# A change to a kernel

A Trainium2 kernel in Tile for eight cores. Each change is traced through the code before it is run; then its result is given, and at the end why.

## The inputs

From the reference program:

~~~python
kernel_name = 'mk_seq_postln_d1_jaxref_r4_962933'
~~~

The reference program's inputs, by name, type and shape, before any split over the cores:

~~~text
L0_attn_x: bfloat16 [1, 4096, 256]
L0_attn_Wqkv: bfloat16 [256, 768]
L0_attn_bqkv: bfloat16 [768]
L0_attn_gamma_q: bfloat16 [256]
L0_attn_beta_q: bfloat16 [256]
L0_attn_gamma_k: bfloat16 [256]
L0_attn_beta_k: bfloat16 [256]
L0_attn_Wo: bfloat16 [256, 256]
L0_attn_bo: bfloat16 [256]
L0_ffn_sg_w: bfloat16 [512, 256]
L0_ffn_su_w: bfloat16 [512, 256]
L0_ffn_sd_w: bfloat16 [256, 512]
L0_ffn_router_w: bfloat16 [8, 256]
L0_ffn_routing_bias: bfloat16 [8]
L0_ffn_wg: bfloat16 [8, 512, 256]
L0_ffn_wu: bfloat16 [8, 512, 256]
L0_ffn_wd: bfloat16 [8, 256, 512]
~~~

## The kernel

This version passes the check below.

~~~python
import ml_dtypes
import numpy as np
import concourse.bass as bass
import concourse.tile as tile
from concourse import mybir
BF = mybir.dt.bfloat16
F32 = mybir.dt.float32
ACTF = mybir.ActivationFunctionType
OP = mybir.AluOpType
RANKS = ("core_a", "core_b", "hbm")
P = 128
NT = 4
H = 16
D = 16
G = D + 1
WSH = 384
WEX = 3072
def input_shard_spec():
    return {
        "L0_attn_x": (None, RANKS, None),
        "L0_ffn_sg_w": (RANKS, None),
        "L0_ffn_su_w": (RANKS, None),
        "L0_ffn_sd_w": (RANKS, None),
        "L0_ffn_wg": (RANKS, None, None),
        "L0_ffn_wu": (RANKS, None, None),
        "L0_ffn_wd": (RANKS, None, None),
    }
def _const_table():
    p = np.arange(P)[:, None]
    m = np.arange(P)[None, :]
    cols = {}
    cols["ident"] = (p == m)
    cols["causal"] = (p <= m)
    cols["strict"] = (p < m)
    cols["ones"] = np.ones((P, P))
    cols["fold"] = (p % 16 == m % 16)
    cols["row0"] = (p == 0) & (m >= 0)
    cols["block"] = np.repeat((p // 16 == np.arange(8)[None, :])[:, :, None], G, 2).reshape(P, 8 * G)
    offs, parts, at = {}, [], 0
    for k, v in cols.items():
        offs[k] = (at, v.shape[1])
        at += v.shape[1]
        parts.append(np.asarray(v, np.float32))
    return np.concatenate(parts, 1).astype(ml_dtypes.bfloat16), offs
def _rank_table():
    r = np.arange(8)[:, None, None]
    p = np.arange(P)[None, :, None]
    m = np.arange(P)[None, None, :]
    return ((p % 16 == m % 16) & (p // 16 < r)).astype(ml_dtypes.bfloat16).reshape(8 * P, P)
def kernel(tc: tile.TileContext, ins: dict, outs: list) -> None:
    nc = tc.nc
    out = outs[0]
    x = ins["L0_attn_x"]
    pid = nc.partition_id()
    tab, offs = _const_table()
    ctab = nc.inline_tensor(tab, name="ctab")
    rtab = nc.inline_tensor(_rank_table(), name="rtab")
    par = np.stack([(np.arange(P) // 16) % 2 == 0, (np.arange(P) // 16) % 2 == 1], 1).astype(np.float32)
    ptab = nc.inline_tensor(par, name="ptab")
    V, S, T, GP = nc.vector, nc.scalar, nc.tensor, nc.gpsimd
    import contextlib
    with contextlib.ExitStack() as st:
        cst = st.enter_context(tc.sbuf_pool(name="cst", bufs=1))
        wk = st.enter_context(tc.sbuf_pool(name="wk", bufs=2))
        psA = st.enter_context(tc.psum_pool(name="psA", bufs=4))
        psB = st.enter_context(tc.psum_pool(name="psB", bufs=4))
        def ct(shape, dt, name):
            return cst.tile(shape, dt, name=name)
        xs = ct([P, NT, 256], BF, "xs")
        wqkv = ct([P, 2, 768], BF, "wqkv")
        C = ct([P, tab.shape[1]], BF, "C")
        nc.sync.dma_start(out=xs[:], in_=x[0].rearrange("(b p) c -> p b c", p=P))
        nc.scalar.dma_start(out=C[:], in_=ctab[:, :])
        nc.sync.dma_start(out=wqkv[:], in_=ins["L0_attn_Wqkv"][:, :].rearrange("(h p) n -> p h n", p=P))
        pq = ct([P, 2], F32, "parq")
        nc.scalar.dma_start(out=pq[:], in_=ptab[:, :])
        bq = ct([P, 768], BF, "bq")
        V.memset(bq[:], 0.0)
        nc.scalar.dma_start(out=bq[0:1, :], in_=ins["L0_attn_bqkv"][:].unsqueeze(0))
        gq = ct([P, 4, 2], BF, "gq")
        for i, n in enumerate(["gamma_q", "beta_q"]):
            nc.scalar.dma_start(
                out=gq[:, i, :],
                in_=ins["L0_attn_" + n][:].rearrange("(h p) -> p h", p=P),
                allow_slow_non_contiguous=True,
            )
        gk = ct([P, 2, 256], BF, "gk")
        for i, n in enumerate(["gamma_k", "beta_k"]):
            nc.scalar.dma_start(out=gk[:, i, :], in_=ins["L0_attn_" + n][:].partition_broadcast(P))
        wgn = ct([P, 4, 256], BF, "wgn")
        wun = ct([P, 4, 256], BF, "wun")
        wdn = ct([P, 2, 512], BF, "wdn")
        nc.sync.dma_start(out=wgn[:], in_=ins["L0_ffn_wg"][0].rearrange("(b p) c -> p b c", p=P))
        nc.sync.dma_start(out=wun[:], in_=ins["L0_ffn_wu"][0].rearrange("(b p) c -> p b c", p=P))
        nc.sync.dma_start(out=wdn[:], in_=ins["L0_ffn_wd"][0].rearrange("(b p) c -> p b c", p=P))
        sgu = ct([P, 256], BF, "sgu")
        nc.sync.dma_start(out=sgu[0:64, :], in_=ins["L0_ffn_sg_w"][:, :])
        nc.sync.dma_start(out=sgu[64:128, :], in_=ins["L0_ffn_su_w"][:, :])
        sdn = ct([32, 512], BF, "sdn")
        nc.sync.dma_start(out=sdn[:], in_=ins["L0_ffn_sd_w"][:, :])
        wo = ct([P, 2, 256], BF, "wo")
        nc.sync.dma_start(out=wo[:], in_=ins["L0_attn_Wo"][:, :].rearrange("(h p) n -> p h n", p=P))
        bo = ct([P, 256], BF, "bo")
        V.memset(bo[:], 0.0)
        nc.sync.dma_start(out=bo[0:1, :], in_=ins["L0_attn_bo"][:].unsqueeze(0))
        rwn = ct([8, 256], BF, "rwn")
        nc.sync.dma_start(out=rwn[:], in_=ins["L0_ffn_router_w"][:, :])
        rbb = ct([P, 8], BF, "rbb")
        nc.sync.dma_start(out=rbb[:], in_=ins["L0_ffn_routing_bias"][:].partition_broadcast(P))
        rm = ct([P, P], BF, "rm")
        nc.sync.dma_start(out=rm[:], in_=rtab[bass.ds(pid * P, P), :])
        def cc_(k):
            a, n = offs[k]
            return C[:, a : a + n]
        ident = cc_("ident")
        s16 = ct([16, 2 * 8 * G], BF, "s16")
        sall = ct([P, 2 * 8 * G], BF, "sall")
        wmine = ct([P, WEX + WSH], BF, "wmine")
        wall = ct([P, 8, WEX + WSH], BF, "wall")
        ymine = ct([P, NT, 256], BF, "ymine")
        yall = ct([P, 8, NT, 256], BF, "yall")
        cc = st.enter_context(
            tc.collective(
                replica_groups=[list(range(8))],
                shared_outs=[sall[:], wall[:], yall[:]],
                sems=3,
            )
        )
        sem_s, sem_w, sem_y = cc.sems
        xT = ct([P, 2, 512], BF, "xT")
        for hf in range(2):
            tp = psB.tile([P, 512], BF, name="tp", tag="b")
            for tb in range(NT):
                T.transpose(tp[:, tb * P : (tb + 1) * P], xs[:, tb, hf * P : (hf + 1) * P], ident)
            if hf == 0:
                V.tensor_copy(xT[:, hf, :], tp[:])
            else:
                S.copy(xT[:, hf, :], tp[:])
        vaug = ct([P, NT, H, G], BF, "vaug")
        V.memset(vaug[:], 1.0)
        qn = ct([P, NT, 256], BF, "qn")
        kn = ct([P, NT, 256], BF, "kn")
        for tb in range(NT):
            ts = slice(tb * P, (tb + 1) * P)
            qk = psA.tile([P, 512], F32, name="qk", tag="a")
            T.matmul(qk[:], cc_("row0"), bq[:, 0:512], start=True, stop=False)
            T.matmul(qk[:], xT[:, 0, ts], wqkv[:, 0, 0:512], start=False, stop=False)
            T.matmul(qk[:], xT[:, 1, ts], wqkv[:, 1, 0:512], start=False, stop=True)
            vp = psB.tile([P, 256], F32, name="vp", tag="b")
            T.matmul(vp[:], cc_("row0"), bq[:, 512:768], start=True, stop=False)
            T.matmul(vp[:], xT[:, 0, ts], wqkv[:, 0, 512:768], start=False, stop=False)
            T.matmul(vp[:], xT[:, 1, ts], wqkv[:, 1, 512:768], start=False, stop=True)
            S.copy(vaug[:, tb, :, 0:D], vp[:].rearrange("p (h g) -> p h g", h=H))
            bs = wk.tile([P, 2, 6], F32, name="bs")
            mv = wk.tile([P, 2, 2], F32, name="mv")
            for i in range(2):
                V.bn_stats(bs[:, i, :], qk[:, i * 256 : (i + 1) * 256])
                V.bn_aggr(mv[:, i, :], bs[:, i, :])
            rs = wk.tile([P, 2], F32, name="rs")
            S.activation(rs[:], mv[:, :, 1], ACTF.Sqrt, scale=256.0 / 255.0)
            V.tensor_scalar(rs[:], rs[:], 1e-6, None, OP.add)
            V.reciprocal(rs[:], rs[:])
            nm = wk.tile([P, 2], F32, name="nm")
            V.scalar_tensor_tensor(nm[:], mv[:, :, 0], -1.0, rs[:], OP.mult, OP.mult)
            S.activation(qn[:, tb, :], qk[:, 0:256], ACTF.Identity, bias=nm[:, 0:1], scale=rs[:, 0:1])
            V.tensor_scalar(kn[:, tb, :], qk[:, 256:512], mv[:, 1, 0:1], rs[:, 1:2], OP.subtract, OP.mult)
            V.tensor_tensor(kn[:, tb, :], kn[:, tb, :], gk[:, 0, :], OP.mult)
            V.tensor_tensor(kn[:, tb, :], kn[:, tb, :], gk[:, 1, :], OP.add)
            V.tensor_tensor(kn[:, tb, :], kn[:, tb, :], kn[:, tb, :], OP.mult)
        kvl = ct([P, NT, 2, 8 * G], BF, "kvl")
        kvp = [psA.tile([P, 8 * G], F32, name="kvp", tag="a") for _ in range(2)]
        for tb in range(NT):
            for hf in range(2):
                T.matmul(
                    kvp[hf][:],
                    kn[:, tb, hf * P : (hf + 1) * P],
                    vaug[:, tb, hf * 8 : hf * 8 + 8, :],
                    start=tb == 0,
                    stop=tb == NT - 1,
                    skip_group_check=True,
                )
                V.tensor_tensor(kvl[:, tb, hf, :], kvp[hf][:], cc_("block"), OP.mult)
        sp = psB.tile([P, 2 * 8 * G], F32, name="sp", tag="b")
        T.matmul(sp[:], cc_("fold"), kvl[:, NT - 1, :, :], start=True, stop=True)
        V.tensor_copy(s16[:], sp[0:16, :])
        inc = cc.remote_dma_broadcast_einops(sall[:], s16[:], remote_sem=sem_s, repeat="R f c -> S (R f) c")
        cc.wait_inc(sem_s, inc, acquire=[sall[:]])
        pieces = []
        for src, base in ((wgn, 0), (wun, 1024)):
            for hf in range(2):
                pieces.append((base + hf * 512, [(src[:, b, hf * P : (hf + 1) * P]) for b in range(4)]))
        for bb in range(2):
            pieces.append((2048 + bb * 512, [wdn[:, j, (2 * bb + i) * P : (2 * bb + i + 1) * P] for i in range(2) for j in range(2)]))
        pieces.append((WEX, [sgu[:, 0:P], sgu[:, P:256]]))
        for n, (base, srcs) in enumerate(pieces):
            tp = psB.tile([P, 512], BF, name="wtp", tag="b")
            for i, s in enumerate(srcs):
                T.transpose(tp[:, i * P : (i + 1) * P], s, ident)
            w = len(srcs) * P
            if n % 2 == 0:
                V.tensor_copy(wmine[:, base : base + w], tp[:, 0:w])
            else:
                S.copy(wmine[:, base : base + w], tp[:, 0:w])
        tp = psB.tile([P, 128], BF, name="wtp2", tag="b")
        for b in range(4):
            T.transpose(tp[:, b * 32 : (b + 1) * 32], sdn[:, b * P : (b + 1) * P], ident[0:32, 0:32])
        V.tensor_copy(wmine[:, WEX + 256 : WEX + 384], tp[:])
        inc = cc.remote_dma_broadcast_einops(wall[:], wmine[:], remote_sem=sem_w, repeat="R p f -> S p R f")
        cc.wait_inc(sem_w, inc, acquire=[wall[:]])
        ab = ct([P, 2, 2, 2], F32, "ab")
        for pr in range(2):
            for i in range(2):
                V.tensor_scalar(ab[:, pr, i, :], gq[:, i, :], pq[:, pr : pr + 1], None, OP.mult)
        qT = ct([P, 2, 2, 512], BF, "qT")
        kT = ct([P, 2, 512], BF, "kT")
        for hf in range(2):
            tp = psB.tile([P, 512], BF, name="tp", tag="b")
            for tb in range(NT):
                T.transpose(tp[:, tb * P : (tb + 1) * P], qn[:, tb, hf * P : (hf + 1) * P], ident)
            for pr in range(2):
                S.activation(
                    qT[:, pr, hf, :], tp[:], ACTF.Square, bias=ab[:, pr, 1, hf : hf + 1], scale=ab[:, pr, 0, hf : hf + 1]
                )
            tp = psB.tile([P, 512], BF, name="tp", tag="b")
            for tb in range(NT):
                T.transpose(tp[:, tb * P : (tb + 1) * P], kn[:, tb, hf * P : (hf + 1) * P], ident)
            V.tensor_copy(kT[:, hf, :], tp[:])
        ops = []
        causal4 = cc_("causal").unsqueeze(1).to_broadcast([P, 4, P])
        for tb in range(NT):
            ts = slice(tb * P, (tb + 1) * P)
            pT = wk.tile([P, H, P], BF, name="pT")
            for j in range(4):
                sc = psA.tile([P, 4, P], F32, name="sc", tag="a")
                rows = slice(32 * j, 32 * j + 32)
                for n in range(4):
                    hf, pr = n // 2, n % 2
                    T.matmul(sc[:, n, :], kT[rows, hf, ts], qT[rows, pr, hf, ts], start=True, stop=True)
                V.tensor_tensor(pT[:, 4 * j : 4 * j + 4, :], sc[:], causal4, OP.mult)
            o = psB.tile([P, H, G], F32, name="o", tag="b")
            ops.append(o)
            for n in range(H):
                j, hf, pr = n // 4, (n % 4) // 2, n % 2
                h = hf * 8 + 2 * j + pr
                T.matmul(o[:, h, :], pT[:, n, :], vaug[:, tb, h, :], start=n == 0, stop=False, skip_group_check=True)
            if tb > 0:
                for hf in range(2):
                    for pr in range(2):
                        T.matmul(
                            o[:, hf * 8 : hf * 8 + 8, :],
                            qT[:, pr, hf, ts],
                            kvl[:, tb - 1, hf, :],
                            start=False,
                            stop=False,
                            skip_group_check=True,
                        )
        rp = psA.tile([P, 2 * 8 * G], F32, name="rp", tag="a")
        T.matmul(rp[:], rm[:], sall[:], start=True, stop=True)
        kvr = ct([P, 2, 8 * G], BF, "kvr")
        for hf in range(2):
            V.tensor_tensor(kvr[:, hf, :], rp[:, hf * 8 * G : (hf + 1) * 8 * G], cc_("block"), OP.mult)
        tp = psB.tile([P, 16], BF, name="rtp", tag="b")
        for hf in range(2):
            T.transpose(tp[:, hf * 8 : hf * 8 + 8], rwn[:, hf * P : (hf + 1) * P], ident[0:8, 0:8])
        rwT = ct([P, 2, 8], BF, "rwT")
        V.tensor_copy(rwT[:], tp[:].rearrange("p (h e) -> p h e", h=2))
        eps = ct([P, 1], F32, "eps")
        V.memset(eps[:], 1e-5)
        x1 = ct([P, NT, 256], F32, "x1")
        hi = ct([P, 2, 512], BF, "hi")
        lo = ct([P, 2, 512], BF, "lo")
        def layernorm(dst, r, eng):
            bs = wk.tile([P, 6], F32, name="lbs")
            mv = wk.tile([P, 2], F32, name="lmv")
            V.bn_stats(bs[:], r)
            V.bn_aggr(mv[:], bs[:])
            rs = wk.tile([P, 1], F32, name="lrs")
            S.activation(rs[:], mv[:, 1:2], ACTF.Sqrt, bias=eps[:])
            V.reciprocal(rs[:], rs[:])
            V.tensor_scalar(dst, r, mv[:, 0:1], rs[:], OP.subtract, OP.mult)
        for tb in range(NT):
            ts = slice(tb * P, (tb + 1) * P)
            o = ops[tb]
            for hf in range(2):
                for pr in range(2):
                    T.matmul(
                        o[:, hf * 8 : hf * 8 + 8, :],
                        qT[:, pr, hf, ts],
                        kvr[:, hf, :],
                        start=False,
                        stop=hf == 1 and pr == 1,
                        skip_group_check=True,
                    )
            z = wk.tile([P, H], F32, name="z")
            V.tensor_scalar(z[:], o[:, :, D], 1e-6, None, OP.add)
            V.reciprocal(z[:], z[:])
            at = wk.tile([P, H, D], BF, name="at")
            V.tensor_tensor(at[:], o[:, :, 0:D], z[:].unsqueeze(2).to_broadcast([P, H, D]), OP.mult)
            tp = psA.tile([P, 256], BF, name="atp", tag="a")
            for hf in range(2):
                T.transpose(tp[:, hf * P : (hf + 1) * P], at[:, hf * 8 : hf * 8 + 8, :], ident)
            aT = wk.tile([P, 2, P], BF, name="aT")
            S.copy(aT[:], tp[:].rearrange("p (h t) -> p h t", h=2))
            pr_ = psA.tile([P, 256], F32, name="prj", tag="a")
            T.matmul(pr_[:], cc_("row0"), bo[:], start=True, stop=False)
            T.matmul(pr_[:], aT[:, 0, :], wo[:, 0, :], start=False, stop=False)
            T.matmul(pr_[:], aT[:, 1, :], wo[:, 1, :], start=False, stop=True)
            r = wk.tile([P, 256], F32, name="r")
            V.tensor_tensor(r[:], pr_[:], xs[:, tb, :], OP.add)
            layernorm(x1[:, tb, :], r[:], V)
            xh = wk.tile([P, 256], BF, name="xh")
            S.copy(xh[:], x1[:, tb, :])
            xl = wk.tile([P, 256], BF, name="xl")
            V.tensor_tensor(xl[:], x1[:, tb, :], xh[:], OP.subtract)
            for src, dst in ((xh, hi), (xl, lo)):
                tp = psA.tile([P, 256], BF, name="xtp", tag="a")
                for hf in range(2):
                    T.transpose(tp[:, hf * P : (hf + 1) * P], src[:, hf * P : (hf + 1) * P], ident)
                S.copy(dst[:, :, ts], tp[:].rearrange("p (h t) -> p h t", h=2))
        lg = psB.tile([P, NT, 8], F32, name="lg", tag="b")
        for tb in range(NT):
            ts = slice(tb * P, (tb + 1) * P)
            for n, (s, hf) in enumerate([(hi, 0), (hi, 1), (lo, 0), (lo, 1)]):
                T.matmul(lg[:, tb, :], s[:, hf, ts], rwT[:, hf, :], start=n == 0, stop=n == 3)
        pb = ct([P, NT, 8], F32, "pb")
        V.tensor_tensor(pb[:], lg[:], rbb[:].unsqueeze(1).to_broadcast([P, NT, 8]), OP.add)
        S.activation(pb[:], pb[:], ACTF.Sigmoid)
        mx = ct([P, NT, 8], F32, "mx")
        for tb in range(NT):
            V.max(mx[:, tb, :], pb[:, tb, :])
        sm = ct([P, NT], F32, "sm")
        V.tensor_tensor(sm[:], mx[:, :, 0], mx[:, :, 1], OP.add)
        V.reciprocal(sm[:], sm[:])
        wt = ct([P, NT, 8], F32, "wt")
        V.tensor_tensor(wt[:], pb[:], mx[:, :, 1:2].to_broadcast([P, NT, 8]), OP.is_ge)
        V.tensor_tensor(wt[:], wt[:], pb[:], OP.mult)
        V.tensor_tensor(wt[:], wt[:], sm[:].unsqueeze(2).to_broadcast([P, NT, 8]), OP.mult)
        wsg = ct([P, 2, 2, 8, 64], BF, "wsg")
        for hf in range(2):
            for which in range(2):
                a = WEX + hf * P + which * 64
                GP.tensor_copy(wsg[:, which, hf], wall[:, :, a : a + 64])
        for e in range(9):
            hT = wk.tile([P, 4, 512], BF, name="hT")
            for b in range(4):
                gu = []
                for which in range(2):
                    ps = psA.tile([P, 512], F32, name="gu", tag="a")
                    gu.append(ps)
                    for hf in range(2):
                        if e < 8:
                            a = which * 1024 + hf * 512 + b * P
                            lhs = wall[:, e, a : a + P]
                        else:
                            lhs = wsg[:, which, hf, 2 * b : 2 * b + 2, :]
                        T.matmul(ps[:], lhs, hi[:, hf, :], start=hf == 0, stop=hf == 1)
                sl = wk.tile([P, 512], BF, name="sl")
                S.activation(sl[:], gu[0][:], ACTF.Silu)
                V.tensor_tensor(hT[:, b, :], gu[1][:], sl[:], OP.mult)
            for tb in range(NT):
                ts = slice(tb * P, (tb + 1) * P)
                y = psB.tile([P, 256], F32, name="y", tag="b")
                for b in range(4):
                    if e < 8:
                        rhs = wall[:, e, 2048 + b * 256 : 2304 + b * 256]
                    else:
                        rhs = wall[:, :, WEX + 256 + b * 32 : WEX + 288 + b * 32]
                    T.matmul(y[:], hT[:, b, ts], rhs, start=b == 0, stop=b == 3)
                if e < 8:
                    V.scalar_tensor_tensor(x1[:, tb, :], y[:], wt[:, tb, e : e + 1], x1[:, tb, :], OP.mult, OP.add)
                else:
                    V.tensor_tensor(x1[:, tb, :], y[:], x1[:, tb, :], OP.add)
        for tb in range(NT):
            layernorm(ymine[:, tb, :], x1[:, tb, :], V)
        inc = cc.remote_dma_broadcast_einops(yall[:], ymine[:], remote_sem=sem_y, repeat="R p b c -> S p R b c")
        cc.wait_inc(sem_y, inc, acquire=[yall[:]])
        nc.sync.dma_start(out=out[0].rearrange("(r b p) c -> p r b c", r=8, p=P), in_=yall[:])
~~~

## The check

Each version is built for the chip and then run in the instruction-level simulator with its race detector on. The run must end, and the outputs must be finite and agree with the reference within bounds. A version can fail by a data race, a semaphore race, a deadlock, NaN or inf, wrong values, a read of memory that it has not written, or a refusal by the build. The simulator fills memory that was never written with NaN and refuses most reads of bytes that still belong to an earlier tile. Tile gives a tile its slot at its first write; tiles of one tag take their slots in the order in which the code first writes them, while other ready work may be reordered; a deadlock over slots is found when the kernel is built.

## Change 1, to the kernel above

~~~diff
--- before.py
+++ after.py
@@ -3,6 +3,7 @@
 import concourse.bass as bass
 import concourse.tile as tile
 from concourse import mybir
+from concourse.dve_ops import TENSOR_MUL_SAT
 BF = mybir.dt.bfloat16
 F32 = mybir.dt.float32
 ACTF = mybir.ActivationFunctionType
@@ -57,6 +58,24 @@
     rtab = nc.inline_tensor(_rank_table(), name="rtab")
     par = np.stack([(np.arange(P) // 16) % 2 == 0, (np.arange(P) // 16) % 2 == 1], 1).astype(np.float32)
     ptab = nc.inline_tensor(par, name="ptab")
+    p = np.arange(P)[:, None]
+    FH = mybir.dt.float16
+    i8 = nc.inline_tensor(
+        np.concatenate(
+            [
+                np.arange(8)[None, :] + 0 * p,
+                512 * np.arange(8)[None, :] + 0 * p,
+                p // 16 == np.arange(8)[None, :],
+                2 * (np.arange(NT)[None, :] * P + p),
+            ],
+            1,
+        ).astype(np.float32),
+        name="i8",
+    )
+    io = nc.inline_tensor(
+        np.concatenate([np.arange(P)[None, :] % 16 + 0 * p, np.arange(256)[None, :] + 0 * p], 1).astype(np.float16),
+        name="io",
+    )
     V, S, T, GP = nc.vector, nc.scalar, nc.tensor, nc.gpsimd
     import contextlib
     with contextlib.ExitStack() as st:
@@ -109,6 +128,12 @@
         nc.sync.dma_start(out=rbb[:], in_=ins["L0_ffn_routing_bias"][:].partition_broadcast(P))
         rm = ct([P, P], BF, "rm")
         nc.sync.dma_start(out=rm[:], in_=rtab[bass.ds(pid * P, P), :])
+        i8s = ct([P, 28], F32, "i8s")
+        nc.sync.dma_start(out=i8s[:], in_=i8[:, :])
+        iota8, e512, blk8, tok = i8s[:, 0:8], i8s[:, 8:16], i8s[:, 16:24], i8s[:, 24:28]
+        ios = ct([P, 384], FH, "ios")
+        nc.sync.dma_start(out=ios[:], in_=io[:, :])
+        iom, ioc = ios[:, 0:P], ios[:, P:384]
         def cc_(k):
             a, n = offs[k]
             return C[:, a : a + n]
@@ -127,6 +152,8 @@
             )
         )
         sem_s, sem_w, sem_y = cc.sems
+        yT = ct([P, 4096, 2], BF, "yT")
+        GP.memset(yT[:], 0.0)
         xT = ct([P, 2, 512], BF, "xT")
         for hf in range(2):
             tp = psB.tile([P, 512], BF, name="tp", tag="b")
@@ -267,7 +294,7 @@
         eps = ct([P, 1], F32, "eps")
         V.memset(eps[:], 1e-5)
         x1 = ct([P, NT, 256], F32, "x1")
-        hi = ct([P, 2, 512], BF, "hi")
+        hi = ct([P, 512, 2], BF, "hi")
         lo = ct([P, 2, 512], BF, "lo")
         def layernorm(dst, r, eng):
             bs = wk.tile([P, 6], F32, name="lbs")
@@ -312,35 +339,140 @@
             S.copy(xh[:], x1[:, tb, :])
             xl = wk.tile([P, 256], BF, name="xl")
             V.tensor_tensor(xl[:], x1[:, tb, :], xh[:], OP.subtract)
-            for src, dst in ((xh, hi), (xl, lo)):
+            for src, dst in ((xh, hi[:, ts, :].rearrange("p t h -> p h t")), (xl, lo[:, :, ts])):
                 tp = psA.tile([P, 256], BF, name="xtp", tag="a")
                 for hf in range(2):
                     T.transpose(tp[:, hf * P : (hf + 1) * P], src[:, hf * P : (hf + 1) * P], ident)
-                S.copy(dst[:, :, ts], tp[:].rearrange("p (h t) -> p h t", h=2))
+                S.copy(dst, tp[:].rearrange("p (h t) -> p h t", h=2))
         lg = psB.tile([P, NT, 8], F32, name="lg", tag="b")
         for tb in range(NT):
             ts = slice(tb * P, (tb + 1) * P)
-            for n, (s, hf) in enumerate([(hi, 0), (hi, 1), (lo, 0), (lo, 1)]):
-                T.matmul(lg[:, tb, :], s[:, hf, ts], rwT[:, hf, :], start=n == 0, stop=n == 3)
+            for n, (s, hf) in enumerate([(0, 0), (0, 1), (1, 0), (1, 1)]):
+                lhs = hi[:, ts, hf] if s == 0 else lo[:, hf, ts]
+                T.matmul(lg[:, tb, :], lhs, rwT[:, hf, :], start=n == 0, stop=n == 3)
         pb = ct([P, NT, 8], F32, "pb")
         V.tensor_tensor(pb[:], lg[:], rbb[:].unsqueeze(1).to_broadcast([P, NT, 8]), OP.add)
         S.activation(pb[:], pb[:], ACTF.Sigmoid)
         mx = ct([P, NT, 8], F32, "mx")
+        mi = ct([P, NT, 8], mybir.dt.uint32, "mi")
         for tb in range(NT):
             V.max(mx[:, tb, :], pb[:, tb, :])
+            V.max_index(mi[:, tb, :], mx[:, tb, :], pb[:, tb, :])
+        mif = ct([P, 2, NT], F32, "mif")
+        V.tensor_copy(mif[:], mi[:, :, 0:2].rearrange("p b c -> p c b"))
+        oh = ct([P, 2, NT, 8], BF, "oh")
+        V.tensor_tensor(
+            oh[:],
+            iota8.unsqueeze(1).unsqueeze(1).to_broadcast([P, 2, NT, 8]),
+            mif[:].unsqueeze(3).to_broadcast([P, 2, NT, 8]),
+            OP.is_equal,
+        )
+        ohs = ct([P, NT, 8], BF, "ohs")
+        V.tensor_tensor(ohs[:], oh[:, 0], oh[:, 1], OP.add)
+        rk = psB.tile([P, NT + 1, 8], F32, name="rk", tag="b")
+        T.matmul(rk[:, 0:NT, :], cc_("strict"), ohs[:], start=True, stop=False, skip_group_check=True)
+        for tb in range(NT):
+            T.matmul(
+                rk[:, tb + 1 :, :],
+                cc_("ones"),
+                ohs[:, tb, :].unsqueeze(1).to_broadcast([P, NT - tb, 8]),
+                start=False,
+                stop=tb == NT - 1,
+                skip_group_check=True,
+            )
+        cnt = ct([1, 8], mybir.dt.int32, "cnt")
+        V.tensor_scalar(cnt[:], rk[0:1, NT, :], 1.0, None, OP.max)
+        R2 = ct([P, NT, 8], F32, "R2")
+        V.tensor_tensor(R2[:], rk[:, 0:NT, :], e512.unsqueeze(1).to_broadcast([P, NT, 8]), OP.add)
+        pt = ct([P, 2, NT, 8], F32, "pt")
+        V.tensor_tensor(pt[:], oh[:], R2[:].unsqueeze(1).to_broadcast([P, 2, NT, 8]), OP.mult)
+        pos = ct([P, 8], F32, "pos")
+        V.tensor_reduce(pos[:], pt[:], axis=mybir.AxisListType.X, op=OP.add)
+        fi = ct([P, 8], mybir.dt.int32, "fi")
+        V.tensor_scalar(fi[:], pos[:], 1.0 / 16.0, -0.46875, OP.mult, OP.add)
+        fl = ct([P, 8], F32, "fl")
+        V.tensor_copy(fl[:], fi[:])
+        md = ct([P, 8], F32, "md")
+        V.scalar_tensor_tensor(md[:], fl[:], -16.0, pos[:], OP.mult, OP.add)
+        FH = mybir.dt.float16
+        A = ct([P, 8, P], FH, "A")
+        B = ct([P, 8, 256], FH, "B")
+        for i in range(8):
+            GP.tensor_scalar(A[:, i, :], iom, md[:, i : i + 1], None, OP.is_equal)
+            V.tensor_scalar(B[:, i, :], ioc, fl[:, i : i + 1], tok[:, i % NT : i % NT + 1], OP.is_equal, OP.mult)
+        ip = psB.tile([P, 256], F32, name="ip", tag="b")
+        for i in range(8):
+            T.matmul(ip[:], A[:, i, :], B[:, i, :], start=i == 0, stop=i == 7)
+        idx = ct([P, 256], mybir.dt.uint16, "idx")
+        V.tensor_copy(idx[:], ip[:])
+        dd = ct([P, 2, 8, 8], BF, "dd")
+        m32 = ct([P, 2, 8], F32, "m32")
+        V.tensor_scalar(m32[:, 0, :], fl[:], 32.0, None, OP.mult)
+        V.tensor_scalar(m32[:, 1, :], md[:], 2.0, None, OP.mult)
+        V.tensor_tensor(
+            dd[:],
+            blk8.unsqueeze(1).unsqueeze(1).to_broadcast([P, 2, 8, 8]),
+            m32[:].unsqueeze(3).to_broadcast([P, 2, 8, 8]),
+            OP.mult,
+        )
+        cp = psB.tile([P, 64], F32, name="cp", tag="b")
+        for i in range(2):
+            T.matmul(cp[:], cc_("fold"), dd[:, i], start=i == 0, stop=i == 1)
+        cidx = ct([P, 64], mybir.dt.uint16, "cidx")
+        V.tensor_copy(cidx[:], cp[:])
         sm = ct([P, NT], F32, "sm")
         V.tensor_tensor(sm[:], mx[:, :, 0], mx[:, :, 1], OP.add)
         V.reciprocal(sm[:], sm[:])
-        wt = ct([P, NT, 8], F32, "wt")
-        V.tensor_tensor(wt[:], pb[:], mx[:, :, 1:2].to_broadcast([P, NT, 8]), OP.is_ge)
-        V.tensor_tensor(wt[:], wt[:], pb[:], OP.mult)
-        V.tensor_tensor(wt[:], wt[:], sm[:].unsqueeze(2).to_broadcast([P, NT, 8]), OP.mult)
+        w2 = ct([P, 2, NT], F32, "w2")
+        V.tensor_tensor(
+            w2[:], mx[:, :, 0:2].rearrange("p b c -> p c b"), sm[:].unsqueeze(1).to_broadcast([P, 2, NT]), OP.mult
+        )
+        dg = ct([P, 2, NT, P], BF, "dg")
+        wB = ct([P, 2, 512, 2], BF, "wB")
+        for c in range(2):
+            for tb in range(NT):
+                V.tensor_scalar(dg[:, c, tb, :], ident, w2[:, c, tb : tb + 1], None, OP.mult)
+            wp = psB.tile([P, 512], F32, name="wp", tag="b")
+            T.matmul(wp[:], cc_("ones"), dg[:, c], start=True, stop=True)
+            S.copy(wB[:, c], wp[:].unsqueeze(2).to_broadcast([P, 512, 2]))
+        regs = {}
+        for eng, k in ((T, "pe"), (S, "act"), (V, "dve")):
+            for e in range(8):
+                n = eng.value_load(cnt[0:1, e : e + 1], min_val=1, max_val=512)
+                r1, r2 = eng.shape_register(2 * e), eng.shape_register(2 * e + 1)
+                eng.move_shape([r1, r2], [[(1, n)], [(2, n)]])
+                regs[k, e] = (r1, r2)
         wsg = ct([P, 2, 2, 8, 64], BF, "wsg")
         for hf in range(2):
             for which in range(2):
                 a = WEX + hf * P + which * 64
-                GP.tensor_copy(wsg[:, which, hf], wall[:, :, a : a + 64])
-        for e in range(9):
+                V.tensor_copy(wsg[:, which, hf], wall[:, :, a : a + 64])
+        racc = [psB.tile([P, 2, 256], F32, name="racc", tag="b") for _ in range(2)]
+        hT = wk.tile([P, 4, 512], BF, name="hTs")
+        for b in range(4):
+            gu = []
+            for which in range(2):
+                ps = psA.tile([P, 512], F32, name="gu", tag="a")
+                gu.append(ps)
+                for hf in range(2):
+                    T.matmul(ps[:], wsg[:, which, hf, 2 * b : 2 * b + 2, :], hi[:, :, hf], start=hf == 0, stop=hf == 1)
+            sl = wk.tile([P, 512], BF, name="sl")
+            S.activation(sl[:], gu[0][:], ACTF.Silu)
+            V.tensor_tensor(hT[:, b, :], gu[1][:], sl[:], OP.mult)
+        for tb in range(NT):
+            ts = slice(tb * P, (tb + 1) * P)
+            for b in range(4):
+                rhs = wall[:, :, WEX + 256 + b * 32 : WEX + 288 + b * 32]
+                T.matmul(
+                    racc[tb // 2][:, tb % 2, :], hT[:, b, ts], rhs,
+                    start=b == 0 and tb % 2 == 0, stop=False, skip_group_check=True,
+                )
+        for e in range(8):
+            xe = wk.tile([P, 512, 2], BF, name="xe")
+            GP.indirect_copy(xe[:], hi[:], idx[:, e * 32 : e * 32 + 32], True)
+            p1, p2 = regs["pe", e]
+            a1, a2 = regs["act", e]
+            v1, v2 = regs["dve", e]
             hT = wk.tile([P, 4, 512], BF, name="hT")
             for b in range(4):
                 gu = []
@@ -348,28 +480,53 @@
                     ps = psA.tile([P, 512], F32, name="gu", tag="a")
                     gu.append(ps)
                     for hf in range(2):
-                        if e < 8:
-                            a = which * 1024 + hf * 512 + b * P
-                            lhs = wall[:, e, a : a + P]
-                        else:
-                            lhs = wsg[:, which, hf, 2 * b : 2 * b + 2, :]
-                        T.matmul(ps[:], lhs, hi[:, hf, :], start=hf == 0, stop=hf == 1)
+                        a = which * 1024 + hf * 512 + b * P
+                        T.matmul(
+                            ps[:].shape_from_register(p1),
+                            wall[:, e, a : a + P],
+                            xe[:, :, hf].shape_from_register(p2),
+                            start=hf == 0,
+                            stop=hf == 1,
+                        )
                 sl = wk.tile([P, 512], BF, name="sl")
-                S.activation(sl[:], gu[0][:], ACTF.Silu)
-                V.tensor_tensor(hT[:, b, :], gu[1][:], sl[:], OP.mult)
+                S.activation(sl[:].shape_from_register(a1), gu[0][:].shape_from_register(a1), ACTF.Silu)
+                V.custom_op(
+                    TENSOR_MUL_SAT,
+                    out=hT[:, b, :].shape_from_register(v1),
+                    in0=gu[1][:].shape_from_register(v1),
+                    in1=sl[:].shape_from_register(v1),
+                    s0=3.3895e38,
+                    s1=-3.3895e38,
+                )
+            for hf in range(2):
+                y = psB.tile([P, 512], F32, name="y", tag="b")
+                for b in range(4):
+                    a = 2048 + b * 256 + hf * P
+                    T.matmul(
+                        y[:].shape_from_register(p1),
+                        wall[:, e, a : a + P],
+                        hT[:, b, :].shape_from_register(p1),
+                        start=b == 0,
+                        stop=b == 3,
+                    )
+                dst = yT[:, e * 512 : (e + 1) * 512, hf]
+                if hf == 0:
+                    S.activation(dst.shape_from_register(a2), y[:].shape_from_register(a1), ACTF.Copy)
+                else:
+                    V.tensor_copy(dst.shape_from_register(v2), y[:].shape_from_register(v1))
+        for c in range(2):
+            yg = wk.tile([P, 512, 2], BF, name="yg")
+            GP.indirect_copy(yg[:], yT[:], cidx[:, c * 32 : c * 32 + 32], True)
+            V.tensor_tensor(yg[:], yg[:], wB[:, c], OP.mult)
             for tb in range(NT):
                 ts = slice(tb * P, (tb + 1) * P)
-                y = psB.tile([P, 256], F32, name="y", tag="b")
-                for b in range(4):
-                    if e < 8:
-                        rhs = wall[:, e, 2048 + b * 256 : 2304 + b * 256]
-                    else:
-                        rhs = wall[:, :, WEX + 256 + b * 32 : WEX + 288 + b * 32]
-                    T.matmul(y[:], hT[:, b, ts], rhs, start=b == 0, stop=b == 3)
-                if e < 8:
-                    V.scalar_tensor_tensor(x1[:, tb, :], y[:], wt[:, tb, e : e + 1], x1[:, tb, :], OP.mult, OP.add)
-                else:
-                    V.tensor_tensor(x1[:, tb, :], y[:], x1[:, tb, :], OP.add)
+                for hf in range(2):
+                    T.matmul(
+                        racc[tb // 2][:, tb % 2, hf * P : (hf + 1) * P], yg[:, ts, hf], ident,
+                        start=False, stop=c == 1 and hf == 1, skip_group_check=True,
+                    )
+        for tb in range(NT):
+            V.tensor_tensor(x1[:, tb, :], racc[tb // 2][:, tb % 2, :], x1[:, tb, :], OP.add)
         for tb in range(NT):
             layernorm(ymine[:, tb, :], x1[:, tb, :], V)
         inc = cc.remote_dma_broadcast_einops(yall[:], ymine[:], remote_sem=sem_y, repeat="R p b c -> S p R b c")
~~~

### Trace

1. Hunks in order.
- Import `TENSOR_MUL_SAT`.
- Inline tables `i8` (28 fp32 columns) and `io` (384 fp16 columns).
- Loads into `i8s`, `ios`, with views `iota8, e512, blk8, tok, iom, ioc`.
- `yT` [P,4096,2] bf16, zeroed by GpSimd.
- `hi` becomes [P,512,2]; its writers and the router matmul follow.
- Routing: `mi, mif, oh, ohs, rk, cnt, R2, pos, fi, fl, md, A, B, ip, idx, dd, cp, cidx`; `wt` gives way to `w2, dg, wB`.
- Counts go into shape registers on PE, ACT and DVE; the `wsg` copies move from GpSimd to Vector.
- Shared expert first, into two `racc` tiles of tag "b".
- Experts 0..7 on gathered `xe`, register-length operands, results in `yT`.
- Two gathers `yg` through `cidx`, weighted, added into `racc`; then `x1`.

2. Tables. `i8` has 8+8+8+4 = 28 columns, matching `[P, 28]` and the slices 0:8, 8:16, 16:24, 24:28. `io` has 128+256 = 384, matching `iom` and `ioc`. Each is loaded by a DMA into its own tile before use. Integers to 255 and token values to 2*511 = 1022 are exact in fp16.

3. Space. The large additions per partition are `yT` 16 KiB, `B` 4 KiB, `wB` 4 KiB, `A` 2 KiB, `dg` 2 KiB, and the double-buffered `hTs` 8 KiB, `xe` 4 KiB, `yg` 4 KiB. About 45 KiB joins `wall` (54 KiB), `yall` (16 KiB) and the smaller tiles. The total stays tens of KiB below about 208 KiB.

4. `hi` layout. The copy writes `hi[:, ts, :].rearrange("p t h -> p h t")`, shape [P,2,128], from a PSUM view [P,2,128]. For tb=0 and tb=3 tokens 0..127 and 384..511 are written, both halves. The router reads `hi[:, ts, hf]`, the shared expert `hi[:, :, hf]`: stride two, in bounds, all bytes written.

5. Does `rk` count correctly? The first matmul has `start=True` and writes rows 0..3. Row 4 has never been written by this tile, yet tb=0 writes rows 1..4 with `start=False`. The Trainium skill's PSUM page says the starting matmul clears the written bits of the whole bank on its quadrants, and M is 128. Row 4 is therefore overwritten at tb=0 and accumulated at tb=1..3. Broadcast sizes 4,3,2,1 equal the widths of `rk[:, tb + 1 :, :]`. Row 4 ends as the totals; rows 0..3 hold the count in earlier blocks plus the strict prefix.

6. Positions. `pos = rank + 512*e`, from 0 to 4095. For pos = 16k+m, `pos/16 - 0.46875` lies between k-0.46875 and k+0.46875. Rounding to nearest gives k; truncation would give k-1 for m=0. The int conversion's rounding is not stated. The symmetric offset fits rounding, so this stays a small open risk. `pos` is [P,8] where the reduction yields [P,2,4]: eight elements, c-major. Whether the builder insists on equal rank is not shown.

7. `idx`. `A[p,i,m]` is one where m%16 = md; `B` carries the token where the column equals fl. Column e*32+r, row q receives the token of slot 16r+q of expert e. Positions are unique, so each cell gets at most one addend. Empty slots hold 0 and fetch token 0, which is finite. The last expert's columns 224..255 close the 256. The fp32 sum converts exactly to uint16.

8. `cidx`. Token t sits at row t%16, column c*32 + tb*8 + p//16. `dd` places `32*fl` and `2*md` in column `p//16` of group (c,tb), and `fold` replicates by p%16. The sum is 2*pos, at most 8190, inside the 8192 elements per partition of `yT`. `32*fl` has an 8-bit significand, so bf16 is exact. The doubled indices suit an element-offset gather of pairs; the definition of `indirect_copy` is left out.

9. Could a register-length read meet unwritten memory? With n=1, n=130 or n=512, the gate and up matmuls write n PSUM columns, Silu reads n through `a1`, the multiply reads n from `gu[1]` and `sl` and writes n of `hT`, and the down matmul reads n through `p1`. All engines load the same `cnt[0:1, e : e + 1]`. An expert without tokens has count 1 through `OP.max`, fetching token 0. `xe` is fully gathered beforehand. No read exceeds its write.

10. `yT`. ACT writes hf=0 and DVE hf=1 with stride 2 for n entries from e*512. The bytes are disjoint, and the start of the hf=1 half is 2-byte aligned, which is legal for bf16 in SBUF. The gather reads the whole tile, after all those writers and `GP.memset(yT[:], 0.0)`; Tile orders by tile access history. Unwritten tails hold zero.

11. PSUM slots of tag "b". The order is lg, rk, ip, cp, wp, wp, racc, racc, then y. Each racc takes the slot of a consumed tile and keeps it to the end, leaving two slots for sixteen `y` tiles. Every `y` is released by its own copy, which needs no later tag-b tile. From lg on, tag "a" carries only `gu` pairs. No cycle appears.

12. `racc` accumulation. `racc[0]` starts at tb=0,b=0; tb=1 uses `start=False` on bits cleared in that bank, so it overwrites, then adds. `racc[1]` starts at tb=2. The expert contributions all use `start=False` on set bits. `yg[:, ts, hf]` as lhsT against `ident` gives token by feature, and feature order hf*128+p matches the down slice `a = 2048 + b * 256 + hf * P`.

13. Weights. `w2` is mx0/sm and mx1/sm, matching the removed normalised `wt`. `ones` times the diagonal gives the weight of token tb*128+p on every partition. bf16 rounding of y, weight and product adds relative errors near 2^-8, small before a final layernorm and bf16 output.

14. Engines. GpSimd touches only SBUF. Each gather's indices are replicated in every 16-partition group, so no core needs another's. DVE instructions have at most one PSUM tensor: `custom_op` takes `gu[1]` from PSUM and `sl` from SBUF. The two-SBUF-input ones all start at partition 0. `TENSOR_MUL_SAT` clamps just below bf16's maximum; its body is left out. The moved `wsg` copies read `wall` after the existing acquire.

15. Registers. Each engine uses shape registers 0..15, one pair per expert, written once before use. No pair is rewritten while pending. The number of such registers and the scheduler's handling of them are not printed.

16. Weighing. No printed line yields a certain fault. The residual risks are the unseen builders (register shapes, custom op, gather index meaning) and the integer rounding. The riskiest new access is the gather from `yT`, closed by the bound 2*4095 = 8190 and by the memset and copies that precede it. The forecast is a pass.

Verdict before the run: it passes the check (chance of passing: 73 in 100).

### Result

The version passed the check.

## Why change 1 passed

A near version read memory that it had not written, or went out of bounds:

~~~text
concourse.bass_interp.WorkerFailure: Worker process crashed during simulation: 1 (exit code 1), 2 (exit code 1), 3 (exit code 1), 4 (exit code 1), 5 (exit code 1), 6 (exit code 1), 7 (exit code 1), 8 (exit code 1)
Worker 1 raised RuntimeError: Attempt to read data for sbuf tensor yT_1258 (id: 130) accessed memory that's partially uninitialized
(The other workers' errors are in this exception's `raised`, and on stderr.)
~~~

From that version to this one:

~~~diff
--- before.py
+++ after.py
@@ -153,4 +153,6 @@
         )
         sem_s, sem_w, sem_y = cc.sems
+        yT = ct([P, 4096, 2], BF, "yT")
+        GP.memset(yT[:], 0.0)
         xT = ct([P, 2, 512], BF, "xT")
         for hf in range(2):
@@ -466,5 +468,4 @@
                     start=b == 0 and tb % 2 == 0, stop=False, skip_group_check=True,
                 )
-        yT = ct([P, 4096, 2], BF, "yT")
         for e in range(8):
             xe = wk.tile([P, 512, 2], BF, name="xe")
~~~

The weakest place is the second gather, `GP.indirect_copy(yg[:], yT[:], cidx[:, c * 32 : c * 32 + 32], True)`. Its source operand is the whole of `yT`, 4096 slots of two bf16 values. The experts fill only part of it: for each e, `dst.shape_from_register(a2)` and `dst.shape_from_register(v2)` write the first n entries of the 512 at `e * 512`, where n is that expert's token count (at least 1). A core's 512 tokens with two experts each name 1024 slots, and at most six empty experts write one slot more each, so at least 3066 of the 4096 stay unwritten by the experts.

`GP.memset(yT[:], 0.0)`, placed right after the semaphores are named, writes all of them first. Tile orders it before the register-length copies because they write the same tile.

The near version differs only in creating `yT` just before the expert loop, with no memset. Its run stopped with "Attempt to read data for sbuf tensor yT_1258 (id: 130) accessed memory that's partially uninitialized". The message does not name the reader, but it is this gather, since no other line of the kernel reads `yT`. The deciding rule comes from the check and the message: an `indirect_copy` whose source operand covers bytes never written is refused. The indices select only slots of routed tokens, so the refusal likely concerns the operand as a whole.

The trace in hindsight. Step 10 decided it: the gather "reads the whole tile" after the memset and "Unwritten tails hold zero"; step 16 names the same access.

Step 11 holds, with its "leaving two slots for sixteen `y` tiles". `psB` has four slots, and `sp`, `wtp` and others come before the listed tiles; two racc held does leave two, and 8 experts times 2 halves is 16, so that count stands. Its order "ip, cp, wp, wp, racc, racc" also matches the code.

False: step 3, "tens of KiB below about 208 KiB". The tiles of `cst` and two of each tile of `wk` add up to about 199 KiB per partition, which leaves only about 9 KiB; the version still fits.

Steps 6, 8, 14 and 15 rested on left-out definitions: the int conversion, `indirect_copy`, `TENSOR_MUL_SAT` and the shape registers. The pass settles these for the simulator on these inputs; the chip is not run.

To carry over. When a dense per-expert result is replaced by register-length writes into a buffer that a gather takes whole, check that every byte of the gather's source operand was written, not only the slots its indices select.
